# A change to a kernel

A Trainium2 kernel in raw Bass. Each change is traced through the code before it is run; then its result is given, and at the end why.

## The inputs

The reference program's inputs, by name, type and shape:

~~~text
x: float32 [4, 128, 128, 128]
L0_conv_A_kernel: float32 [128, 7, 7]
L0_conv_B_kernel: float32 [128, 7, 7]
L0_conv_gate_A_kernel: float32 [128, 7, 7]
L0_conv_gate_B_kernel: float32 [128, 7, 7]
L0_conv_W_out: float32 [128, 128]
L0_conv_b_out: float32 [128]
L1_conv_wf0: float32 [128, 128]
L1_conv_uf0: float32 [128, 128]
L1_conv_bf0: float32 [128]
L1_conv_wf1: float32 [128, 128]
L1_conv_uf1: float32 [128, 128]
L1_conv_bf1: float32 [128]
L1_conv_wi: float32 [128, 128]
L1_conv_ui: float32 [128, 128]
L1_conv_bi: float32 [128]
L1_conv_wo: float32 [128, 128]
L1_conv_uo: float32 [128, 128]
L1_conv_bo: float32 [128]
L1_conv_wc: float32 [128, 128]
L1_conv_uc: float32 [128, 128]
L1_conv_bc: float32 [128]
~~~

## The kernel

This version passes the check below. Parts that the changes do not touch are left out, as marked.

~~~python
from contextlib import ExitStack
import numpy as np
import concourse.bass as bass
from concourse import mybir
F32 = mybir.dt.float32
F16 = mybir.dt.float16
BF16 = mybir.dt.bfloat16
I32 = mybir.dt.int32
ALU = mybir.AluOpType
ACT = mybir.ActivationFunctionType
P = 128
B, HW, C = 4, 128, 128
T = 8
NT = HW // T
TILES = NT * NT
PH = T * T
K = 7
HALO = K // 2
UP, TP = NT + 2, NT + 1
PLANE = UP * TP
XP = NT * TP + NT
XROW = XP + 1
GC = 4
G = C // GC
GN_EPS = 1e-5
SCAN_EPS = 1e-6
STEPS = 8
PLAIN = 1.0 - 0.5 ** STEPS
SROWS = HW + T - 1
DIAGS = 2 * HW - 1
GATES = ("f0", "f1", "i", "o", "c")
NSIG = 4
NG = len(GATES)
W_EXP = 13
EXPONENT = 0x7F800000
TINY = 2.0 ** -100
CORNER = 2 * K - 1
SLOTS = 4
CONV_RING = 3
STAT_AHEAD = 2
TAP_GROUPS = (3, 5, 7, 9, 11, 13, 15)
W_MAX_GROUP = 17
def hold(engine, sem, value, held):
    engine.wait_ge(sem, value)
    engine.sem_inc(held, 1)
def kept_buffers(nc, ctx):
    def sb(name, shape, dtype=F32):
        return ctx.enter_context(nc.sbuf_tensor(name, shape, dtype))
    return {
        "kernels": sb("kernels", [P, 2, K * K]),
        "tap_sum": sb("tap_sum", [P, 1]),
        "corner_conv": sb("corner_conv", [P, K, K * B]),
        "bias": sb("gate_bias", [P, NG]),
        "ps_scale": sb("ps_scale", [P, 1]),
        "w_split": sb("gate_w_split", [P, 2, 2, NG, P], F16),
        "w_bias": sb("gate_w_bias", [P, NSIG * P], BF16),
    }
def stage1(nc, keep, x_tiles, toeplitz, corner_x, corner_kernels, lstm_w, lstm_b, lstm_b_row, conv_out, stats_out):
    with ExitStack() as ctx:
        def sb(name, shape):
            return ctx.enter_context(nc.sbuf_tensor(name, shape, F32))
        def sem(name):
            return ctx.enter_context(nc.semaphore(name))
        x_in = [sb(f"x_in{s}", [P, GC, B, PLANE]) for s in range(SLOTS)]
        toep = [sb(f"toep{s}", [P, GC, 2, P]) for s in range(SLOTS)]
        gate = [sb(f"gate{s}", [P, B * TILES]) for s in range(2)]
        prod = [sb(f"prod{s}", [P, 2, B * TILES]) for s in range(2)]
        soft = [sb(f"soft{s}", [P, 2 * B * TILES]) for s in range(2)]
        all_ones = sb("all_ones", [P, P])
        bn = sb("bn", [P, B, 6])
        mv = sb("mv", [P, B, 2])
        dev = sb("dev", [P, B])
        ssq = sb("ssq", [P, B])
        var_eps = [sb(f"var_eps{s}", [P, B]) for s in range(2)]
        minus_half = sb("minus_half", [P, B])
        shift_scale = [sb(f"shift_scale{s}", [P, 2, B]) for s in range(SLOTS)]
        corner = sb("corner", [P, CORNER, CORNER * B])
        w = sb("gate_w", [P, 2 * NG * P])
        w_abs = sb("gate_w_abs", [P, 2 * NG * P])
        w_max = sb("w_max", [P, 4])
        w_scale = sb("w_scale", [P, 1])
        bias_row = sb("gate_bias_row", [P, NSIG * P])
        bias_rest = sb("gate_bias_rest", [P, 2, NSIG * P])
        bias_bf = ctx.enter_context(nc.sbuf_tensor("gate_bias_bf", [P, 3, NSIG * P], BF16))
        conv_ps = [ctx.enter_context(nc.psum_tensor(f"conv_ps{r}", [P, B * TILES], F32)) for r in range(CONV_RING)]
        mean_ps = ctx.enter_context(nc.psum_tensor("mean_ps", [P, 512], F32))
        ssq_ps = ctx.enter_context(nc.psum_tensor("ssq_ps", [P, 512], F32))
        x_loaded = [sem(f"x_loaded{s}") for s in range(SLOTS)]
        toep_loaded = [sem(f"toep_loaded{s}") for s in range(SLOTS)]
        conv_stored = [sem(f"conv_stored{s}") for s in range(2)]
        stats_stored = [sem(f"stats_stored{s}") for s in range(SLOTS)]
        ones_set = sem("ones_set")
        half_set = sem("half_set")
        held = sem("held")
        bn_done = sem("bn_done")
        part_mean = sem("part_mean")
        sum_mean = sem("sum_mean")
        dev_step = sem("dev_step")
        part_ssq = sem("part_ssq")
        sum_ssq = sem("sum_ssq")
        var_ready = sem("var_ready")
        rstd_ready = sem("rstd_ready")
        normed = sem("normed")
        conv_done = sem("conv_done")
        gate_done = sem("gate_done")
        prod_done = sem("prod_done")
        abs_done = sem("abs_done")
        exp_done = sem("exp_done")
        log_done = sem("log_done")
        soft_done = sem("soft_done")
        corner_loaded = sem("corner_loaded")
        w_loaded = sem("w_loaded")
        prepared = sem("prepared")
        w_part_max = sem("w_part_max")
        w_all_max = sem("w_all_max")
        block = ctx.enter_context(nc.Block())
        @block.sync
        def _(sp):
            def load(g):
                s = g % SLOTS
                used = GC * B * PLANE
                for half in range(2):
                    skip = half * (TP + 1)
                    src = x_tiles[g].rearrange("p c t -> p (c t)")[:, skip:used]
                    sp.dma_start(x_in[s][half * PH:(half + 1) * PH].rearrange("p c b t -> p (c b t)")[:, 0:used - skip],
                                 src).then_inc(x_loaded[s], 16)
                sp.dma_start(toep[s][:].rearrange("k c r m -> k (c r m)"), toeplitz[g]).then_inc(toep_loaded[s], 16)
            def store(g):
                s = g % SLOTS
                sp.wait_ge(rstd_ready, g + 1)
                sp.dma_start(stats_out[g:g + 1], shift_scale[s][0:1].rearrange("p k b -> p k b")
                             ).then_inc(stats_stored[s], 16)
                sp.wait_ge(soft_done, g + 1)
                sp.dma_start(conv_out[g * 2:g * 2 + 2].rearrange("q p t -> p q t"),
                             soft[g % 2][:].rearrange("p (q t) -> p q t", q=2)).then_inc(conv_stored[g % 2], 16)
            for g in range(2):
                load(g)
            sp.dma_start(corner[:], corner_x).then_inc(corner_loaded, 16)
            sp.dma_start(keep["kernels"][:], corner_kernels).then_inc(corner_loaded, 16)
            for g in range(2, SLOTS):
                load(g)
            sp.dma_start(w[:], lstm_w).then_inc(w_loaded, 16)
            sp.dma_start(keep["bias"][:], lstm_b).then_inc(w_loaded, 16)
            sp.dma_start(bias_row[:], lstm_b_row.partition_broadcast(P)).then_inc(w_loaded, 16)
            for g in range(G):
                if g + SLOTS < G:
                    sp.wait_ge(conv_done, GC * (g + 1))
                    load(g + SLOTS)
                if g >= 1:
                    store(g - 1)
            store(G - 1)
            for s in range(SLOTS):
                sp.wait_ge(stats_stored[s], 16 * (G // SLOTS))
            for s in range(2):
                sp.wait_ge(conv_stored[s], 16 * (G // 2))
        @block.gpsimd
        def _(pool):
            pool.memset(minus_half[:], -0.5).then_inc(half_set, 1)
            pool.wait_ge(half_set, 1)
            for g in range(G):
                s = g % SLOTS
                pool.wait_ge(var_ready, g + 1)
                if g >= SLOTS:
                    pool.wait_ge(stats_stored[s], 16 * (g // SLOTS))
                pool.tensor_tensor(shift_scale[s][:, 1, :], var_eps[g % 2][:], minus_half[:], ALU.pow
                                   ).then_inc(rstd_ready, 1)
                hold(pool, rstd_ready, g + 1, held)
                for b in range(B):
                    xs = x_in[s][:, :, b, 0:XP]
                    op = pool.tensor_scalar(xs, xs, shift_scale[s][:, 0, b:b + 1], shift_scale[s][:, 1, b:b + 1],
                                            ALU.add, ALU.mult)
                op.then_inc(normed, 1)
                if g == W_MAX_GROUP:
                    hold(pool, w_part_max, 1, held)
                    pool.partition_all_reduce(w_max[:, 1:2], w_max[:, 0:1], P, bass.bass_isa.ReduceOp.max
                                              ).then_inc(w_all_max, 1)
        @block.tensor
        def _(pe):
            def sum_of_means(g):
                pe.wait_ge(part_mean, g + 1)
                pe.matmul(mean_ps[:, 0:B], all_ones[:], mv[:, :, 0], start=True, stop=True).then_inc(sum_mean, 1)
            def sum_of_squares(g):
                pe.wait_ge(part_ssq, g + 1)
                pe.matmul(ssq_ps[:, 0:B], all_ones[:], ssq[:], start=True, stop=True).then_inc(sum_ssq, 1)
            def channel(g, c):
                m = g * GC + c
                if m >= CONV_RING:
                    pe.wait_ge(prod_done, m - CONV_RING + 1)
                for bb in range(0, B, 2):
                    for right in range(2):
                        rhs = tiles_of(x_in[g % SLOTS], c, bb, right)
                        mm = pe.matmul(conv_ps[m % CONV_RING][:, bb * TILES:(bb + 2) * TILES],
                                       toep[g % SLOTS][:, c, right, :], rhs, start=(right == 0), stop=(right == 1))
                mm.then_inc(conv_done, 1)
            pe.wait_ge(ones_set, 1)
            for g in range(STAT_AHEAD):
                sum_of_means(g)
                sum_of_squares(g)
            for g in range(G):
                pe.wait_ge(normed, g + 1)
                pe.wait_ge(toep_loaded[g % SLOTS], 16 * (g // SLOTS + 1))
                channel(g, 0)
                channel(g, 1)
                channel(g, 2)
                if g + STAT_AHEAD < G:
                    sum_of_means(g + STAT_AHEAD)
                channel(g, 3)
                if g + STAT_AHEAD < G:
                    sum_of_squares(g + STAT_AHEAD)
        @block.scalar
        def _(act):
            def sigmoid(g, c):
                m = g * GC + c
                main = slice(c % 2 * PH, c % 2 * PH + PH)
                other = slice(PH - c % 2 * PH, P - c % 2 * PH)
                act.wait_ge(conv_done, m + 1)
                act.activation(gate[c // 2][main], conv_ps[m % CONV_RING][other], ACT.Sigmoid).then_inc(gate_done, 1)
            def exp_log(g):
                act.preload_act_table_set("natural_log_exp_and_others")
                act.wait_ge(abs_done, g + 1)
                act.activation(soft[g % 2][:], soft[g % 2][:], ACT.Exp, scale=-1.0).then_inc(exp_done, 1)
                act.wait_ge(exp_done, g + 1)
                act.activation(soft[g % 2][:], soft[g % 2][:], ACT.Ln, bias=1.0).then_inc(log_done, 1)
            act.preload_act_table_set("sigmoid_and_others")
            for g in range(G):
                sigmoid(g, 0)
                sigmoid(g, 1)
                if g:
                    exp_log(g - 1)
                    act.preload_act_table_set("sigmoid_and_others")
                sigmoid(g, 2)
                sigmoid(g, 3)
            exp_log(G - 1)
        @block.vector
        def _(dve):
            def part_means(g):
                s = g % SLOTS
                dve.wait_ge(x_loaded[s], 32 * (g // SLOTS + 1))
                for b in range(B):
                    half = x_in[s][:, :, b, 0:NT * TP].rearrange("p c (u t) -> p c u t", t=TP)
                    op = dve.bn_stats(bn[:, b, :], half[:, :, 0:NT:2, 0:NT])
                op.then_inc(bn_done, 1)
                dve.wait_ge(bn_done, g + 1)
                for b in range(B):
                    op = dve.bn_aggr(mv[:, b, :], bn[:, b, :])
                op.then_inc(part_mean, 1)
            def part_squares(g):
                s = g % SLOTS
                dve.wait_ge(sum_mean, g + 1)
                if g >= SLOTS:
                    dve.wait_ge(normed, g - SLOTS + 1)
                    dve.wait_ge(stats_stored[s], 16 * (g // SLOTS))
                dve.tensor_scalar(shift_scale[s][:, 0, :], mean_ps[:, 0:B], -1.0 / P, None, ALU.mult
                                  ).then_inc(dev_step, 1)
                dve.wait_ge(dev_step, 3 * g + 1)
                dve.tensor_tensor(dev[:], mv[:, :, 0], shift_scale[s][:, 0, :], ALU.add).then_inc(dev_step, 1)
                dve.wait_ge(dev_step, 3 * g + 2)
                dve.tensor_tensor(dev[:], dev[:], dev[:], ALU.mult).then_inc(dev_step, 1)
                dve.wait_ge(dev_step, 3 * g + 3)
                dve.tensor_tensor(ssq[:], dev[:], mv[:, :, 1], ALU.add).then_inc(part_ssq, 1)
            def variance(g):
                dve.wait_ge(sum_ssq, g + 1)
                if g >= 2:
                    dve.wait_ge(rstd_ready, g - 1)
                dve.tensor_scalar(var_eps[g % 2][:], ssq_ps[:, 0:B], 1.0 / P, GN_EPS, ALU.mult, ALU.add
                                  ).then_inc(var_ready, 1)
            def multiply(g, c):
                m = g * GC + c
                main = slice(c % 2 * PH, c % 2 * PH + PH)
                dve.wait_ge(gate_done, m + 1)
                dve.tensor_tensor(prod[g % 2][main, c // 2], conv_ps[m % CONV_RING][main], gate[c // 2][main], ALU.mult
                                  ).then_inc(prod_done, 1)
            def flat(g):
                return prod[g % 2][:].rearrange("p q t -> p (q t)")
            def absolute(g):
                dve.wait_ge(prod_done, GC * (g + 1))
                if g >= 2:
                    dve.wait_ge(conv_stored[g % 2], 16 * (g // 2))
                dve.tensor_scalar(soft[g % 2][:].bitcast(I32), flat(g).bitcast(I32), 0x7FFFFFFF, None,
                                  ALU.bitwise_and).then_inc(abs_done, 1)
            def softplus(g):
                dve.wait_ge(log_done, g + 1)
                dve.scalar_tensor_tensor(out=soft[g % 2][:], in0=flat(g), scalar=0.0, in1=soft[g % 2][:],
                                         op0=ALU.max, op1=ALU.add).then_inc(soft_done, 1)
            chained = [0]
            def chain(op):
                chained[0] += 1
                op.then_inc(prepared, 1)
                dve.wait_ge(prepared, chained[0])
            def corner_taps(p):
                acc = keep["corner_conv"]
                if p == 0:
                    dve.wait_ge(corner_loaded, 32)
                    dve.tensor_reduce(keep["tap_sum"][:], keep["kernels"][:, 1, :], mybir.AxisListType.X, ALU.add)
                for q in range(K):
                    src = corner[:, K - 1 - p:2 * K - 1 - p, (K - 1 - q) * B:(2 * K - 1 - q) * B]
                    tap = keep["kernels"][:, 1, p * K + q:p * K + q + 1]
                    if p == q == 0:
                        chain(dve.tensor_scalar(acc[:], src, tap, None, ALU.mult))
                    else:
                        chain(dve.scalar_tensor_tensor(out=acc[:], in0=src, scalar=tap, in1=acc[:],
                                                       op0=ALU.mult, op1=ALU.add))
            def largest_weights():
                dve.wait_ge(w_loaded, 48)
                chain(dve.tensor_scalar(w_abs[:].bitcast(I32), w[:].bitcast(I32), 0x7FFFFFFF, None, ALU.bitwise_and))
                dve.tensor_reduce(w_max[:, 0:1], w_abs[:], mybir.AxisListType.X, ALU.max).then_inc(w_part_max, 1)
                dve.memset(keep["w_bias"][:], 0.0)
            def weight_scale():
                dve.wait_ge(w_all_max, 1)
                chain(dve.tensor_scalar(w_max[:, 2:3], w_max[:, 1:2], TINY, None, ALU.max))
                chain(dve.tensor_scalar(w_max[:, 3:4].bitcast(I32), w_max[:, 2:3].bitcast(I32), EXPONENT, None,
                                        ALU.bitwise_and))
                chain(dve.reciprocal(w_max[:, 2:3], w_max[:, 3:4]))
                chain(dve.tensor_scalar(w_scale[:], w_max[:, 2:3], 2.0 ** W_EXP, None, ALU.mult))
                chain(dve.tensor_scalar(keep["ps_scale"][:], w_max[:, 3:4], 2.0 ** -W_EXP, None, ALU.mult))
            def split_weights():
                chain(dve.tensor_scalar(w[:], w[:], w_scale[:, 0:1], None, ALU.mult))
                hi, lo = (keep["w_split"][:, q].rearrange("p a g m -> p (a g m)") for q in range(2))
                chain(dve.tensor_copy(hi, w[:]))
                chain(dve.tensor_tensor(lo, w[:], hi, ALU.subtract))
            def split_bias():
                chain(dve.tensor_scalar(bias_row[:], bias_row[:], w_scale[:, 0:1], None, ALU.mult))
                chain(dve.tensor_copy(bias_bf[:, 0], bias_row[:]))
                chain(dve.tensor_tensor(bias_rest[:, 0], bias_row[:], bias_bf[:, 0], ALU.subtract))
                chain(dve.tensor_copy(bias_bf[:, 1], bias_rest[:, 0]))
                chain(dve.tensor_tensor(bias_rest[:, 1], bias_rest[:, 0], bias_bf[:, 1], ALU.subtract))
                chain(dve.tensor_copy(bias_bf[:, 2], bias_rest[:, 1]))
                for q in range(3):
                    row = slice(32 * q, 32 * q + 1)
                    op = dve.tensor_copy(keep["w_bias"][row, :], bias_bf[row, q])
                chain(op)
            def extra(g):
                if g in TAP_GROUPS:
                    corner_taps(TAP_GROUPS.index(g))
                elif g == W_MAX_GROUP:
                    largest_weights()
                elif g == W_MAX_GROUP + 4:
                    weight_scale()
                elif g == W_MAX_GROUP + 5:
                    split_weights()
                elif g == W_MAX_GROUP + 6:
                    split_bias()
            dve.memset(all_ones[:], 1.0).then_inc(ones_set, 1)
            for g in range(STAT_AHEAD):
                part_means(g)
                part_squares(g)
                variance(g)
            for g in range(G):
                multiply(g, 0)
                if g + STAT_AHEAD < G:
                    part_means(g + STAT_AHEAD)
                multiply(g, 1)
                extra(g)
                if g:
                    softplus(g - 1)
                multiply(g, 2)
                if g + STAT_AHEAD < G:
                    part_squares(g + STAT_AHEAD)
                multiply(g, 3)
                absolute(g)
                if g + STAT_AHEAD < G:
                    variance(g + STAT_AHEAD)
            softplus(G - 1)
def tiles_of(x, c, b, right):
    rows = x[:, c, b:b + 2, right * TP:(right + NT) * TP].rearrange("p b (u t) -> p b u t", t=TP)
    return rows[:, :, :, 0:NT]
CHUNK = T // 2
CHUNKS = 2 * T
RING = 4
BANKS = 4
UNITS = CHUNKS * CHUNK // 2
S_LEN = (T - 1) * 2 * HW + T - 1 + HW * HW
def corner_phases(chunk):
    i, half = divmod(chunk, 2)
    if i <= HALO:
        th, row = 0, i + HALO
    elif i >= T - HALO:
        th, row = NT - 1, i - (T - HALO)
    else:
        return None
    if half == 0:
        return th, row, 0, HALO, HALO + 1, 0
    return th, row, 1, 0, HALO, NT - 1
def stage2(nc, keep, ln, conv, stats, x_res, w_out, b_out, group_mean, x2_skewed, x2_last):
    with ExitStack() as ctx:
        def sb(name, shape):
            return ctx.enter_context(nc.sbuf_tensor(name, shape, F32))
        def sem(name):
            return ctx.enter_context(nc.semaphore(name))
        h_in = [sb(f"h_in{s}", [P, CHUNK, TILES]) for s in range(RING)]
        x_in = [sb(f"xr_in{s}", [P, CHUNK * TILES]) for s in range(RING)]
        skewed = [sb("skewed0", [P, S_LEN]), x2_last]
        w_raw = sb("w_raw", [P, P])
        w_plain = sb("w_plain", [P, P])
        eps_col = sb("eps_col", [P, 1])
        b_col = sb("b_col", [P, 1])
        bias = sb("bias2", [P, 1])
        gn = sb("gn", [P, 2, B])
        shift = sb("shift", [P, B])
        zed = sb("zed", [P, K * K * B])
        cc = sb("cc", [P, K * K * B])
        cc4 = sb("cc4", [P, K * K * B])
        factor = sb("factor", [P, K, K, B])
        avg = sb("avg", [P, P])
        bn = sb("bn2", [P, B, UNITS, 6])
        mv = sb("mv2", [P, B, 2])
        dev = sb("dev2", [P, B])
        var_eps = sb("var_eps2", [P, B])
        minus_half = sb("minus_half2", [P, B])
        ps = [ctx.enter_context(nc.psum_tensor(f"y_ps{s}", [P, 2 * TILES], F32)) for s in range(BANKS)]
        small_ps = ctx.enter_context(nc.psum_tensor("small_ps", [P, 512], F32))
        small_loaded = sem("small_loaded")
        gn_loaded = sem("gn_loaded")
        h_loaded = [sem(f"h_loaded{s}") for s in range(RING)]
        x_loaded = [sem(f"xr_loaded{s}") for s in range(RING)]
        stored = [sem(f"skewed_stored{s}") for s in range(2)]
        weights_ready = sem("weights_ready")
        bias_ps = sem("bias_ps")
        prep = sem("prep")
        corner_gate = sem("corner_gate")
        corner_sig = sem("corner_sig")
        corner_a = sem("corner_a")
        factor_ready = sem("factor_ready")
        held = sem("held2")
        patch = sem("patch")
        patched = sem("patched")
        y_done = sem("y_done")
        y_used = sem("y_used")
        folded = sem("folded")
        stat_ps = sem("stat_ps")
        stat_step = sem("stat_step2")
        var_ready = sem("var_ready2")
        ln_ready = sem("ln_ready")
        acc = keep["corner_conv"]
        block = ctx.enter_context(nc.Block())
        GRANT = 2 * RING
        IMAGES = 2
        TURNS = B // IMAGES
        def patches_before(chunk):
            return sum(corner_phases(c) is not None for c in range(chunk))
        PATCHES = patches_before(CHUNKS)
        @block.sync
        def _(sp):
            for q in range(2):
                sp.dma_start(gn[:, q, :], stats[:, q, :].unsqueeze(1).broadcast_to([G, GC, B])
                             ).then_inc(gn_loaded, 16)
            sp.dma_start(w_raw[:], w_out).then_inc(small_loaded, 16)
            sp.dma_start(avg[:], group_mean).then_inc(small_loaded, 16)
            sp.dma_start(b_col[:], b_out).then_inc(small_loaded, 16)
            with sp.Fori(0, TURNS) as turn:
                for image in range(IMAGES):
                    b = turn * IMAGES + image
                    for chunk in range(CHUNKS):
                        s = chunk % RING
                        sp.wait_ge(y_used, (b * CHUNKS + chunk) * 2 + (GRANT - 2 * RING + 2))
                        sp.dma_start(h_in[s][:], conv[:, chunk * CHUNK:(chunk + 1) * CHUNK, bass.ds(b, 1), :]
                                     .rearrange("c j b t -> c (j b) t")).then_inc(h_loaded[s], 16)
                        sp.dma_start(x_in[s][:], x_res[bass.ds(b, 1), :, chunk * CHUNK * TILES:(chunk + 1) * CHUNK * TILES]
                                     .rearrange("b c t -> (b c) t")).then_inc(x_loaded[s], 16)
        @block.tensor
        def _(pe):
            pe.wait_ge(weights_ready, 1)
            pe.matmul(small_ps[:, 0:1], w_plain[:], eps_col[:], start=True, stop=True).then_inc(bias_ps, 1)
            with pe.Fori(0, TURNS) as turn:
                for image in range(IMAGES):
                    for chunk in range(CHUNKS):
                        n = (turn * IMAGES + image) * CHUNKS + chunk
                        if corner_phases(chunk) is None:
                            pe.wait_ge(h_loaded[chunk % RING],
                                       ((turn * IMAGES + image) * (CHUNKS // RING) + chunk // RING + 1) * 16)
                        else:
                            pe.wait_ge(patched, (turn * IMAGES + image) * PATCHES + patches_before(chunk) + 1)
                        for half in range(2):
                            bank = (2 * chunk + half) % BANKS
                            pe.wait_ge(y_used, 2 * n + (half + 1 + GRANT - BANKS))
                            pe.matmul(ps[bank][:], w_plain[:], h_in[chunk % RING][:, 2 * half:2 * half + 2, :],
                                      start=True, stop=True).then_inc(y_done, 1)
            pe.wait_ge(stat_step, 1)
            pe.matmul(small_ps[:, 4:4 + B], avg[:], mv[:, :, 0], start=True, stop=True).then_inc(stat_ps, 1)
            pe.wait_ge(stat_step, 5)
            pe.matmul(small_ps[:, 8:8 + B], avg[:], dev[:], start=True, stop=True).then_inc(stat_ps, 1)
        @block.gpsimd
        def _(pool):
            pool.memset(minus_half[:], -0.5)
            pool.wait_ge(factor_ready, 1)
            with pool.Fori(0, TURNS) as turn:
                for image in range(IMAGES):
                    b = turn * IMAGES + image
                    for chunk in range(CHUNKS):
                        s = chunk % RING
                        phases = corner_phases(chunk)
                        if phases is None:
                            continue
                        hold(pool, h_loaded[s], (b * (CHUNKS // RING) + chunk // RING + 1) * 16, held)
                        th, row, j0, col, count, tw = phases
                        k = 2 * (b * PATCHES + patches_before(chunk))
                        cell = h_in[s][:, j0:j0 + count, (th + tw) % NT * NT + th]
                        fac = factor[:, row, col:col + count, bass.ds(b, 1)].rearrange("p k b -> p (k b)")
                        pool.tensor_scalar(cell, cell, SCAN_EPS, None, ALU.add).then_inc(patch, 1)
                        pool.wait_ge(patch, k + 1)
                        pool.tensor_tensor(cell, cell, fac, ALU.mult).then_inc(patch, 1)
                        hold(pool, patch, k + 2, held)
                        pool.tensor_scalar(cell, cell, SCAN_EPS, None, ALU.subtract).then_inc(patched, 1)
            pool.wait_ge(var_ready, 1)
            pool.tensor_tensor(ln[:, 1, :], var_eps[:], minus_half[:], ALU.pow).then_inc(ln_ready, 1)
            pool.wait_ge(ln_ready, 1)
        @block.scalar
        def _(act):
            act.wait_ge(corner_gate, 1)
            act.activation(zed[:], acc[:].rearrange("p i j -> p (i j)"), ACT.Sigmoid).then_inc(corner_sig, 1)
            act.wait_ge(corner_a, 1)
            a = acc[:].rearrange("p i j -> p (i j)")
            act.activation(zed[:], a, ACT.Sigmoid)
            act.activation(cc[:], a, ACT.Sigmoid, scale=-1.0).then_inc(corner_sig, 1)
            for b in range(B):
                image = b % IMAGES
                act.wait_ge(y_used, GRANT + (b + 1) * UNITS)
                rows = skewed[image][:, 0:(HW + T - 1) * HW].rearrange("p (r t i) -> p r t i", t=NT, i=T)
                for k in range(T - 1):
                    op = act.copy(rows[:, k, :, k + 1:T], rows[:, HW + k, :, k + 1:T])
                op.then_inc(folded, 1)
                act.wait_ge(folded, b + 1)
                if b == B - 1:
                    break
                for q in range(4):
                    r0, r1 = q * HW // 4, (q + 1) * HW // 4
                    act.dma_start(x2_skewed[:, b, r0:r1, :].rearrange("c r i -> c (r i)"),
                                  skewed[image][:, r0 * HW:r1 * HW]).then_inc(stored[image], 16)
            for image, images in enumerate((2, 1)):
                act.wait_ge(stored[image], 16 * 4 * (images + 1))
        @block.vector
        def _(dve):
            steps = [0]
            def chain(op):
                steps[0] += 1
                op.then_inc(prep, 1)
                dve.wait_ge(prep, steps[0])
# ... lines 538 to 564 left out
            chain(dve.tensor_tensor(bias[:], small_ps[:, 0:1], b_col[:], ALU.add))
            def target(image, chunk, half, j):
                i, jj = chunk // 2, chunk % 2 * CHUNK + 2 * half + j
                start = (i + jj) * HW + i
                return skewed[image][:, start:start + HW * HW].rearrange("p (u r t i) -> p u r t i", r=T, t=NT, i=T)
            def bank_stats(b, image, chunk, half):
                src = target(image, chunk, half, 0)[:, :, 0:2, :, 0]
                unit = 2 * chunk + half
                out = bn[:, bass.ds(b, 1), unit, :].rearrange("p b s -> p (b s)")
                dve.bn_stats(out, src)
            with dve.Fori(0, TURNS) as turn:
                for image in range(IMAGES):
                    b = turn * IMAGES + image
                    dve.wait_ge(stored[image], turn * 64 + 64)
                    for chunk in range(CHUNKS):
                        s = chunk % RING
                        dve.wait_ge(x_loaded[s], (b * (CHUNKS // RING) + chunk // RING + 1) * 16)
                        for half in range(2):
                            unit = 2 * chunk + half
                            dve.wait_ge(y_done, b * UNITS + unit + 1)
                            for j in range(2):
                                out = target(image, chunk, half, j)[:, :, 0, :, 0]
                                at = (2 * half + j) * TILES
                                op = dve.scalar_tensor_tensor(
                                    out=out, in0=ps[unit % BANKS][:, j * TILES:(j + 1) * TILES].rearrange(
                                        "p (u t) -> p u t", t=NT),
                                    scalar=bias[:, 0:1],
                                    in1=x_in[s][:, at:at + TILES].rearrange("p (u t) -> p u t", t=NT),
                                    op0=ALU.add, op1=ALU.add)
                            op.then_inc(y_used, 1)
# ... lines 595 to 614 left out
ROWS = 8
X2_SLOTS = 2
NORM_ROW = 3
SPLIT_SLOTS = 4
AHEAD = 3
MERGED = 10
DIRECT = 72
GRID = 1.5 * 2.0 ** 13
BIAS_ROWS = 65
def diagonal(d):
    return max(0, d - (HW - 1)), HW - abs(HW - 1 - d)
def lstm_steps():
    steps, before, last = [], [], {}
    for d in range(DIAGS):
        n = diagonal(d)[1]
        for b0, b1 in [(0, B)] if n <= MERGED else [(0, B // 2), (B // 2, B)]:
            before.append(max(last[b] for b in range(b0, b1)) if d else None)
            steps.append((d, b0, b1))
            for b in range(b0, b1):
                last[b] = len(steps) - 1
    return steps, before
def stage3(nc, prepared, ln, x2_skewed, x2_last, out):
    steps, before = lstm_steps()
    last_step_of = {d: k for k, (d, _, _) in enumerate(steps)}
    blocks = [(d0, min(ROWS, DIAGS - d0)) for d0 in range(0, DIAGS, ROWS)]
    with ExitStack() as ctx:
        def sb(name, shape, dtype=F32):
            return ctx.enter_context(nc.sbuf_tensor(name, shape, dtype))
        def sem(name):
            return ctx.enter_context(nc.semaphore(name))
# ... lines 645 to 659 left out
        ps = [ctx.enter_context(nc.psum_tensor(f"gates_ps{s}", [P, NG + 1, 2 * HW], F32)) for s in range(2)]
# ... lines 661 to 672 left out
        A_STEP, A_SIG, A_CAND, A_TANH = 3, 1, 2, 3
        C_STEP, C_KEPT, C_PAIR, C_CELL = 4, 1, 3, 4
        H_STEP, H_OUT, H_HI, H_LO = 3, 1, 2, 3
        def packed(t, k):
            d, b0, b1 = steps[k]
            cols = (b1 - b0) * diagonal(d)[1]
            if len(t.shape) == 3:
                return t[:, :, 0:cols].rearrange("p g (b n) -> p g b n", b=b1 - b0)
            return t[:, 0:cols].rearrange("p (b n) -> p b n", b=b1 - b0)
        def columns(t, k):
            d, b0, b1 = steps[k]
            return t[:, 0:(b1 - b0) * diagonal(d)[1]]
        def x_row(k):
            d, b0, b1 = steps[k]
            i0, n = diagonal(d)
            return xhat[d // ROWS % 2][:, d % ROWS, b0:b1, i0:i0 + n]
        def x_half(k, half):
            d, b0, b1 = steps[k]
            i0, n = diagonal(d)
            return x_split[:, d % SPLIT_SLOTS, half, b0:b1, i0:i0 + n]
        def summed(k):
            d = steps[k][0] + 1
            return d < DIAGS and not MERGED < diagonal(d)[1] <= DIRECT
        def sums_through(k):
            return sum(summed(q) for q in range(k + 1))
        def alternate(k):
            return k + 1 < len(steps) and before[k + 1] is not None and before[k + 1] < k
        block = ctx.enter_context(nc.Block())
        def span(blk):
            d0, rows = blocks[blk]
            if d0 < HW:
                return 0, d0 + rows
            return d0 - (HW - 1), HW
        @block.sync
        def _(sp):
            def load(blk):
                d0, rows = blocks[blk]
                c0, c1 = span(blk)
                s = blk % X2_SLOTS
                if blk >= X2_SLOTS:
                    sp.wait_ge(out_stored[s], 16 * ROWS * (blk // X2_SLOTS))
                r0 = d0 % HW
                for b in range(B - 1):
                    sp.dma_start(x2[s][:, 0:rows, b, c0:c1], x2_skewed[:, b, r0:r0 + rows, c0:c1]
                                 ).then_inc(x2_loaded[s], 16)
                last = x2_last[:, r0 * HW:(r0 + rows) * HW].rearrange("p (r i) -> p r i", i=HW)
                sp.dma_start(x2[s][:, 0:rows, B - 1, c0:c1], last[:, :, c0:c1]).then_inc(x2_loaded[s], 16)
            load(0)
            load(1)
            for blk, (d0, rows) in enumerate(blocks):
                for d in range(d0, d0 + rows):
                    i0, n = diagonal(d)
                    sp.wait_ge(out_added, last_step_of[d] + 1)
                    with nc.allow_non_contiguous_dma(reason="the first and last diagonals are one cell"):
                        sp.dma_start(out[:, d % HW, :, i0:i0 + n], x2[blk % X2_SLOTS][:, d - d0, :, i0:i0 + n]
                                     ).then_inc(out_stored[blk % X2_SLOTS], 16)
                if blk + X2_SLOTS < len(blocks):
                    load(blk + X2_SLOTS)
            for s in range(X2_SLOTS):
                stores = sum(rows for blk, (_, rows) in enumerate(blocks) if blk % X2_SLOTS == s)
                sp.wait_ge(out_stored[s], 16 * stores)
        @block.gpsimd
        def _(pool):
            def normalise(blk):
                d0, rows = blocks[blk]
                c0, c1 = span(blk)
                pool.wait_ge(x2_loaded[blk % X2_SLOTS], 16 * B * (blk // X2_SLOTS + 1))
                if blk >= 2:
                    pool.wait_ge(x_lo_ready, last_step_of[(blk - 1) * ROWS - 1] + 1)
                for b in range(B):
                    op = pool.tensor_scalar(xhat[blk % 2][:, 0:rows, b, c0:c1], x2[blk % X2_SLOTS][:, 0:rows, b, c0:c1],
                                            ln[:, 0, b:b + 1], ln[:, 1, b:b + 1], ALU.add, ALU.mult)
                op.then_inc(xhat_ready, 1)
            normalise(0)
            for k, (d, b0, b1) in enumerate(steps):
                blk, row = divmod(d, ROWS)
                i0, n = diagonal(d)
                if row == NORM_ROW and b0 == 0 and blk + 1 < len(blocks):
                    normalise(blk + 1)
                x = x2[blk % X2_SLOTS][:, row, b0:b1, i0:i0 + n]
                pool.wait_ge(h_done, H_STEP * k + H_OUT)
                pool.tensor_tensor(x, x, h[d % 2][:, b0:b1, 1 + i0:1 + i0 + n], ALU.add).then_inc(out_added, 1)
        @block.tensor
        def _(pe):
            pe.wait_ge(states_clear, 1)
            for k, (d, b0, b1) in enumerate(steps):
                i0, n = diagonal(d)
                gate_ps = {g: packed(ps[k % 2][:, q, :], k) for q, g in enumerate(GATES)}
                def product(g, part, w_half, rhs, start=False, stop=False):
                    return pe.matmul(gate_ps[g], w_split[:, w_half, part, GATES.index(g), :], rhs,
                                     start=start, stop=stop, skip_group_check=True)
                if k >= 2:
                    pe.wait_ge(act_done, A_STEP * (k - 2) + A_CAND)
                for q, g in enumerate(GATES[:NSIG]):
                    pe.matmul(columns(ps[k % 2][:, q, :], k), w_bias[0:BIAS_ROWS, q * P:(q + 1) * P],
                              columns(ones[0:BIAS_ROWS], k), start=(q % 2 == 0), stop=False, skip_group_check=True)
                pe.wait_ge(x_lo_ready, k + 1)
                x_hi, x_lo = x_half(k, 0), x_half(k, 1)
                for g in GATES:
                    product(g, 0, 0, x_hi, start=(g == "c"))
                    product(g, 0, 0, x_lo)
                    product(g, 0, 1, x_hi)
                prev = h_split[(d + 1) % 2]
                if before[k] is not None:
                    pe.wait_ge(h_done, H_STEP * before[k] + H_HI)
                up, left = ([prev[:, half, b0:b1, i0 + q:i0 + q + n] for half in range(2)] for q in range(2))
                summing = before[k] is not None and summed(before[k])
                cells_of = {"f0": [up], "f1": [left], "i": [up, left], "o": [up, left], "c": [up, left]}
                direct = ("f0", "f1") if summing else ("f0", "f1", "i", "o", "c")
                for g in direct:
                    for hi, _ in cells_of[g]:
                        product(g, 1, 0, hi)
                        product(g, 1, 1, hi)
                if before[k] is not None:
                    pe.wait_ge(h_done, H_STEP * before[k] + H_LO)
                for g in direct:
                    for _, lo in cells_of[g]:
                        done = product(g, 1, 0, lo, stop=(lo is cells_of[g][-1][1]))
                    if g in ("o", "c"):
                        done.then_inc(gates_done, 1)
                if summing:
                    pe.wait_ge(sums_done, sums_through(before[k]))
                    hi, lo = hsum[:, 0, b0:b1, i0:i0 + n], hsum[:, 1, b0:b1, i0:i0 + n]
                    for g in ("i", "o", "c"):
                        product(g, 1, 0, hi)
                        product(g, 1, 1, hi)
                        done = product(g, 1, 0, lo, stop=True)
                        if g != "i":
                            done.then_inc(gates_done, 1)
        @block.scalar
        def _(act):
            def x_high(k):
                act.wait_ge(xhat_ready, steps[k][0] // ROWS + 1)
                act.copy(x_half(k, 0), x_row(k)).then_inc(x_hi_ready, 1)
            act.preload_act_table_set("sigmoid_and_others")
            for k in range(AHEAD):
                x_high(k)
            for k, (d, b0, b1) in enumerate(steps):
                i0, n = diagonal(d)
                s = k % 2
                if k >= 2:
                    act.wait_ge(h_done, H_STEP * (k - 2) + H_OUT)
                act.wait_ge(gates_done, 2 * k + 1)
                cols = (b1 - b0) * n
                act.activation(gates[s][:, :, 0:cols], ps[s][:, 0:NSIG, 0:cols], ACT.Sigmoid,
                               scale=ps_scale[:, 0:1]).then_inc(act_done, 1)
                act.wait_ge(gates_done, 2 * k + 2)
                act.activation(columns(cand[s], k), columns(ps[s][:, NSIG, :], k), ACT.Tanh,
                               bias=bias[:, NSIG:NSIG + 1], scale=ps_scale[:, 0:1]).then_inc(act_done, 1)
                if k + AHEAD < len(steps):
                    x_high(k + AHEAD)
                act.wait_ge(cell_done, C_STEP * k + C_CELL)
                act.activation(packed(tanh_c[s], k), cell[d % 2][:, b0:b1, 1 + i0:1 + i0 + n], ACT.Tanh
                               ).then_inc(act_done, 1)
        @block.vector
        def _(dve):
            def x_low(k):
                dve.wait_ge(x_hi_ready, k + 1)
                dve.tensor_tensor(x_half(k, 1), x_row(k), x_half(k, 0), ALU.subtract).then_inc(x_lo_ready, 1)
            for t in (h[0], h[1], cell[0], cell[1], h_split[0], h_split[1], hsum):
                dve.memset(t[:], 0.0)
            dve.memset(ones[:], 1.0).then_inc(states_clear, 1)
            for k in range(AHEAD):
                x_low(k)
            def kept_parts(k):
                d, b0, b1 = steps[k]
                i0, n = diagonal(d)
                dve.wait_ge(act_done, A_STEP * k + A_SIG)
                up = cell[(d + 1) % 2][:, b0:b1, i0:i0 + n]
                up_left = bass.AP(up.tensor, up.offset, [up.ap[0], [1, 2], *up.ap[1:]])
                dve.tensor_tensor(packed(kept[k % 2], k), packed(gates[k % 2][:, 0:2], k), up_left, ALU.mult
                                  ).then_inc(cell_done, 1)
            def kept_sums(k):
                dve.wait_ge(cell_done, C_STEP * k + C_KEPT)
                dve.tensor_tensor(columns(kept_sum[k % 2], k), columns(kept[k % 2][:, 0], k),
                                  columns(kept[k % 2][:, 1], k), ALU.add).then_inc(cell_done, 1)
            def new_part(k):
                dve.wait_ge(act_done, A_STEP * k + A_CAND)
                dve.tensor_tensor(columns(new[k % 2], k), columns(gates[k % 2][:, 2], k), columns(cand[k % 2], k),
                                  ALU.mult).then_inc(cell_done, 1)
            def cells(k):
                d, b0, b1 = steps[k]
                i0, n = diagonal(d)
                dve.wait_ge(cell_done, C_STEP * k + C_PAIR)
                dve.tensor_tensor(cell[d % 2][:, b0:b1, 1 + i0:1 + i0 + n], packed(kept_sum[k % 2], k),
                                  packed(new[k % 2], k), ALU.add).then_inc(cell_done, 1)
            def h_and_its_high(k):
                d, b0, b1 = steps[k]
                i0, n = diagonal(d)
                here = slice(1 + i0, 1 + i0 + n)
                dve.wait_ge(act_done, A_STEP * k + A_TANH)
                if d >= 2:
                    dve.wait_ge(out_added, last_step_of[d - 2] + 1)
                dve.tensor_tensor(h[d % 2][:, b0:b1, here], packed(gates[k % 2][:, 3], k), packed(tanh_c[k % 2], k),
                                  ALU.mult).then_inc(h_done, 1)
                if d + 1 < DIAGS:
                    dve.wait_ge(h_done, H_STEP * k + H_OUT)
                    dve.tensor_scalar(h_split[d % 2][:, 0, b0:b1, here], h[d % 2][:, b0:b1, here], GRID, GRID,
                                      ALU.add, ALU.subtract).then_inc(h_done, 1)
            def h_low(k):
                d, b0, b1 = steps[k]
                i0, n = diagonal(d)
                here = slice(1 + i0, 1 + i0 + n)
                if d + 1 < DIAGS:
                    dve.wait_ge(h_done, H_STEP * k + H_HI)
                    dve.tensor_tensor(h_split[d % 2][:, 1, b0:b1, here], h[d % 2][:, b0:b1, here],
                                      h_split[d % 2][:, 0, b0:b1, here], ALU.subtract).then_inc(h_done, 1)
            def h_sums(k):
                d, b0, b1 = steps[k]
                if summed(k):
                    j0, m = diagonal(d + 1)
                    split = h_split[d % 2]
                    dve.wait_ge(h_done, H_STEP * k + H_LO)
                    dve.tensor_tensor(hsum[:, :, b0:b1, j0:j0 + m], split[:, :, b0:b1, j0:j0 + m],
                                      split[:, :, b0:b1, 1 + j0:1 + j0 + m], ALU.add).then_inc(sums_done, 1)
            kept_parts(0)
            for k, (d, _, _) in enumerate(steps):
                if diagonal(d)[1] > MERGED:
                    new_part(k)
                    kept_sums(k)
                else:
                    kept_sums(k)
                    new_part(k)
                cells(k)
                if k + AHEAD < len(steps):
                    x_low(k + AHEAD)
                h_and_its_high(k)
                h_low(k)
                if alternate(k):
                    kept_parts(k + 1)
                    h_sums(k)
                else:
                    h_sums(k)
                    if k + 1 < len(steps):
                        kept_parts(k + 1)
def build(nc, out, x_tiles, toeplitz, x_res, corner_x, corner_kernels, w_out, b_out, group_mean, lstm_w, lstm_b, lstm_b_row):
    conv = nc.dram_tensor("conv_scratch", (G * 2, P, B * TILES), F32, kind="Internal").ap()
    stats = nc.dram_tensor("stats_scratch", (G, 2, B), F32, kind="Internal").ap()
    x2_skewed = nc.dram_tensor("x2_scratch", (C, B - 1, HW, HW), F32, kind="Internal").ap()
    with ExitStack() as ctx:
        ln = ctx.enter_context(nc.sbuf_tensor("ln", [P, 2, B], F32))
        kept = kept_buffers(nc, ctx)
        stage1(nc, kept, x_tiles, toeplitz, corner_x, corner_kernels, lstm_w, lstm_b, lstm_b_row, conv, stats)
        x2_last = ctx.enter_context(nc.sbuf_tensor("skewed_last", [P, S_LEN], F32))
        stage2(nc, kept, ln, conv.rearrange("q (h ph) (b t) -> (q h) ph b t", h=2, b=B), stats, x_res,
               w_out, b_out, group_mean, x2_skewed, x2_last)
        stage3(nc, kept, ln, x2_skewed, x2_last, out)
def skew_index():
    u, th = np.meshgrid(np.arange(UP), np.arange(TP), indexing="ij")
    return th % NT, (u - th) % NT
def skewed_tiles(x):
    shifted = np.roll(x, (HALO, HALO), (1, 2)).reshape(B, NT, T, NT, T, C)
    th, tw = skew_index()
    tiles = shifted[:, th, :, tw]
    tiles = tiles.reshape(UP, TP, B, T, T, G, GC).transpose(5, 3, 4, 6, 2, 0, 1)
    return np.ascontiguousarray(tiles.reshape(G, PH, GC * B, PLANE))
def toeplitz_of(main, gate):
    out = np.zeros((C, 2, T, T, 2, 2, T, T), main.dtype)
    for down in range(2):
        for i in range(T):
            for io in range(T):
                p = io + 2 * HALO - (T * down + i)
                if not 0 <= p < K:
                    continue
                for right in range(2):
                    for j in range(T):
                        for jo in range(T):
                            q = jo + 2 * HALO - (T * right + j)
                            if 0 <= q < K:
                                out[0::2, down, i, j, right, 0, io, jo] = main[0::2, p, q]
                                out[0::2, down, i, j, right, 1, io, jo] = gate[0::2, p, q]
                                out[1::2, down, i, j, right, 0, io, jo] = gate[1::2, p, q]
                                out[1::2, down, i, j, right, 1, io, jo] = main[1::2, p, q]
    return np.ascontiguousarray(out.reshape(G, GC, P, 2 * P).swapaxes(1, 2).reshape(G, P, GC * 2 * P))
def skewed_residual(x):
    th, tw = skew_index()
    tiles = x.reshape(B, NT, T, NT, T, C)[:, th[:NT, :NT], :, tw[:NT, :NT]]
    return np.ascontiguousarray(tiles.transpose(2, 5, 3, 4, 0, 1).reshape(B, C, PH * TILES))
def corner_region(x):
    at = np.arange(-2 * HALO, 2 * HALO + 1) % HW
    return np.ascontiguousarray(x[:, at][:, :, at].transpose(3, 1, 2, 0).reshape(C, CORNER, CORNER * B))
def unskew(out):
    i = np.arange(HW)
    r = (i[:, None] + i[None, :]) % HW
    return np.ascontiguousarray(out[:, r, :, i[:, None]].transpose(3, 0, 1, 2))
def kernel(**inputs):
    import concourse.bacc as bacc
    from concourse.bass_utils import run_bass_kernel_spmd
    a = {k: np.asarray(v) for k, v in inputs.items()}
    c0, c1 = "L0_conv_", "L1_conv_"
    arrays = {
        "x_tiles": skewed_tiles(a["x"]),
        "toeplitz": toeplitz_of(a[c0 + "B_kernel"], a[c0 + "gate_B_kernel"]),
        "x_res": skewed_residual(a["x"]),
        "corner_x": corner_region(a["x"]),
        "corner_kernels": np.stack([a[c0 + k].reshape(C, K * K) for k in ("A_kernel", "gate_A_kernel")], 1),
        "w_out": a[c0 + "W_out"],
        "b_out": a[c0 + "b_out"].reshape(C, 1),
        "group_mean": np.kron(np.eye(G, dtype=np.float32), np.full((GC, GC), 1.0 / GC, np.float32)),
        "lstm_w": np.stack([np.stack([a[c1 + k + g] for g in GATES], 1) for k in "wu"], 1).reshape(C, -1),
        "lstm_b": np.stack([a[c1 + "b" + g] for g in GATES], 1),
        "lstm_b_row": np.stack([a[c1 + "b" + g] for g in GATES[:NSIG]]).reshape(-1),
    }
    arrays = {k: np.ascontiguousarray(v) for k, v in arrays.items()}
    nc = bacc.Bacc("TRN2", target_bir_lowering=False, num_devices=1)
    args = {k: nc.dram_tensor(k, v.shape, mybir.dt.from_np(v.dtype), kind="ExternalInput").ap()
            for k, v in arrays.items()}
    out = nc.dram_tensor("out", (C, HW, B, HW), F32, kind="ExternalOutput").ap()
    build(nc, out, **args)
    r = run_bass_kernel_spmd(nc, [arrays], core_ids=[0])
    return unskew(r.results[0]["out"])
~~~

## The check

Each version is built for the chip and then run in the instruction-level simulator with its race detector on. The run must end, and the outputs must be finite and agree with the reference within bounds. A version can fail by a data race, a semaphore race, a deadlock, NaN or inf, wrong values, a read of memory that it has not written, or a refusal by the build. The simulator fills memory that was never written with NaN and refuses most reads of bytes that still belong to an earlier tile. The race detector takes semaphore waits and drains, with what follows from them, as order. Queue order serves between TensorE's matmuls and transposes, except in the row-tile case below; on another engine it does not order a compute instruction's write after an earlier compute instruction's read, whatever the distance. It also counts as data races, when nothing orders them, two engines on one PSUM bank and 32-partition quadrant, reads included; two matmuls from different row tiles of one tiling mode into one bank and quadrant; and two Pool instructions in which different Q7 cores both read or both write the same 16 partitions, the cores being counted from each operand's start partition. A wait on an engine's compute instruction covers its earlier compute instructions. Most reads of SBUF or PSUM bytes last written under another tensor's name are refused, padding included.

## Change 1, to the kernel above

~~~diff
--- before.py
+++ after.py
@@ -61,7 +61,7 @@
             return ctx.enter_context(nc.sbuf_tensor(name, shape, F32))
         def sem(name):
             return ctx.enter_context(nc.semaphore(name))
-        x_in = [sb(f"x_in{s}", [P, GC, B, PLANE]) for s in range(SLOTS)]
+        x_in = [sb(f"x_in{s}", [P, GC, B, XROW]) for s in range(SLOTS)]
         toep = [sb(f"toep{s}", [P, GC, 2, P]) for s in range(SLOTS)]
         gate = [sb(f"gate{s}", [P, B * TILES]) for s in range(2)]
         prod = [sb(f"prod{s}", [P, 2, B * TILES]) for s in range(2)]
@@ -118,12 +118,7 @@
         def _(sp):
             def load(g):
                 s = g % SLOTS
-                used = GC * B * PLANE
-                for half in range(2):
-                    skip = half * (TP + 1)
-                    src = x_tiles[g].rearrange("p c t -> p (c t)")[:, skip:used]
-                    sp.dma_start(x_in[s][half * PH:(half + 1) * PH].rearrange("p c b t -> p (c b t)")[:, 0:used - skip],
-                                 src).then_inc(x_loaded[s], 16)
+                sp.dma_start(x_in[s][:].rearrange("p c b t -> p (c b t)"), x_tiles[g]).then_inc(x_loaded[s], 16)
                 sp.dma_start(toep[s][:].rearrange("k c r m -> k (c r m)"), toeplitz[g]).then_inc(toep_loaded[s], 16)
             def store(g):
                 s = g % SLOTS
@@ -235,7 +230,7 @@
         def _(dve):
             def part_means(g):
                 s = g % SLOTS
-                dve.wait_ge(x_loaded[s], 32 * (g // SLOTS + 1))
+                dve.wait_ge(x_loaded[s], 16 * (g // SLOTS + 1))
                 for b in range(B):
                     half = x_in[s][:, :, b, 0:NT * TP].rearrange("p c (u t) -> p c u t", t=TP)
                     op = dve.bn_stats(bn[:, b, :], half[:, :, 0:NT:2, 0:NT])
@@ -351,12 +346,12 @@
                     part_means(g + STAT_AHEAD)
                 multiply(g, 1)
                 extra(g)
+                if g + STAT_AHEAD < G:
+                    part_squares(g + STAT_AHEAD)
+                multiply(g, 2)
+                multiply(g, 3)
                 if g:
                     softplus(g - 1)
-                multiply(g, 2)
-                if g + STAT_AHEAD < G:
-                    part_squares(g + STAT_AHEAD)
-                multiply(g, 3)
                 absolute(g)
                 if g + STAT_AHEAD < G:
                     variance(g + STAT_AHEAD)
@@ -924,8 +919,11 @@
     shifted = np.roll(x, (HALO, HALO), (1, 2)).reshape(B, NT, T, NT, T, C)
     th, tw = skew_index()
     tiles = shifted[:, th, :, tw]
-    tiles = tiles.reshape(UP, TP, B, T, T, G, GC).transpose(5, 3, 4, 6, 2, 0, 1)
-    return np.ascontiguousarray(tiles.reshape(G, PH, GC * B, PLANE))
+    tiles = tiles.reshape(UP, TP, B, T, T, G, GC).transpose(5, 3, 4, 6, 2, 0, 1).reshape(G, PH, GC * B, PLANE)
+    out = np.zeros((G, 2, PH, GC * B, XROW), x.dtype)
+    for half in range(2):
+        out[:, half, :, :, 0:XP] = tiles[..., half * (TP + 1):half * (TP + 1) + XP]
+    return out.reshape(G, P, GC * B * XROW)
 def toeplitz_of(main, gate):
     out = np.zeros((C, 2, T, T, 2, 2, T, T), main.dtype)
     for down in range(2):
~~~

### Trace

1. Hunks in order.
 - `x_in` shrinks from `[P, GC, B, PLANE]` to `[P, GC, B, XROW]`.
 - `load(g)` issues one x DMA where it issued two, so `x_loaded[s]` rises by 16 per load instead of 32.
 - `part_means` waits for `16 * (g // SLOTS + 1)`.
 - In the DVE loop, `part_squares(g + STAT_AHEAD)` moves ahead of `multiply(g, 2)`, and `softplus(g - 1)` moves from before `multiply(g, 2)` to after `multiply(g, 3)`. This touches `prod`, `soft`, `dev`, `ssq`, `mean_ps` and `shift_scale`.
 - The host `skewed_tiles` builds both halves itself, with row length XROW.

2. Shapes. NT = 16, TP = 17, UP = 18, PLANE = 306, XP = 16·17+16 = 288, XROW = 289. The host slice for half 1 is 18:306, exactly 288 wide; half 0 is 0:288. The result is `(G, 128, 16*289)`, with half as the outer partition index, so partitions 0–63 hold half 0 and 64–127 half 1. The old flat load shifted half 1 by TP+1 = 18 elements, so element t of a plane held source t+18; the new rows hold the same. Column 288 is zero on the host and is loaded. The destination flattens to 16·289 columns, which match.

3. Do the readers fit a 289-element row? `part_means` takes 0:272. Pool takes 0:XP = 0:288. `tiles_of` with right = 1 slices 17:289, which ends at XROW, and keeps columns 0:16 of each 17, so its last element read is 17+15·17+15 = 287. All reads are normalised and in bounds. The buffer shrinks, so space is no issue.

4. Counts on `x_loaded[s]`. One DMA gives 16; trip g = 0 waits 16, g = 4 waits 32, g = 31 waits 16·8 = 128. A later load on the slot follows `sp.wait_ge(conv_done, GC * (g + 1))`, which comes after `normed` and thus after the `part_means` that waited. One increment stream per wait value: clean.

5. Can the moved `part_squares` deadlock? In trip g it waits `sum_mean >= g+3`. PE issues `sum_of_means(g+2)` after `channel(g, 2)`, m = 4g+2, which waits `prod_done >= 4g`: met by the previous trip. `part_mean` g+3 was given just before in the same trip. `normed >= g-1` and `stats_stored` for group g-2 need `rstd_ready` g-1 and SP past `store(g-3)`, which needs `softplus(g-3)`, run in trip g-2. No cycle.

6. Can the moved `softplus` deadlock? ACT runs `exp_log(g-1)` between `sigmoid(g, 1)` and `sigmoid(g, 2)`, waiting for `abs_done >= g`, given at the end of trip g-1, and for its own `exp_done >= g`. `multiply(g, 2)` and `multiply(g, 3)` need sigmoids, not `softplus`. `absolute(g)` waits `conv_stored` of group g-2, hence `softplus(g-2)` from trip g-1. It progresses.

7. Statistics buffers. `dev`, `ssq` and `mv` from the previous group are closed by `variance(g+1)`, which waits `sum_ssq >= g+2`: that PE instruction follows `part_ssq` g+2, the last DVE op on them. `mean_ps` is rewritten only after `part_mean`, issued behind that wait. The new place of `part_squares` keeps both orders.

8. Now `prod`, which has two slots. `softplus(g)` reads `in0=flat(g)`, all of `prod[g % 2]`. `multiply(g+2, 0)` writes `prod[g % 2][main, 0]`. Both are on DVE, and the check does not order a DVE write after an earlier DVE read by queue position. What wait lies between the two?
 In the old order, `softplus(0)` came in trip 1 before `multiply(1, 2)`. `absolute(1)` then waited `prod_done >= 8`, an increment by `multiply(1, 3)`, later than `softplus(0)`, and a wait on a compute instruction covers the earlier compute instructions of its engine. That closed the read.
 In the new order, trip 1 runs `multiply(1, 3)`, `softplus(0)`, `absolute(1)`, `variance(3)`, and then trip 2 starts with `multiply(2, 0)`. The wait `prod_done >= 8` now concerns an instruction ahead of `softplus(0)` and says nothing about it.

9. Other waits after `softplus(0)` and before `multiply(2, 0)`'s write:
 - `absolute(1)`: g = 1, so `if g >= 2` skips `conv_stored`.
 - `variance(3)`: `sum_ssq >= 4` and `rstd_ready >= 2`. The PE sum follows `part_ssq` 4, from `part_squares(3)`, ahead of `softplus(0)`; PE behind it has reached `channel(1, 3)`, which waited `prod_done >= 5`. Pool's `rstd_ready` 2 rests on `variance(1)`.
 - `multiply(2, 0)`: `gate_done >= 9`. `sigmoid(2, 0)` waits `conv_done >= 9`, and ACT before it has waited `abs_done >= 1` in `exp_log(0)`, which is `absolute(0)`. `channel(2, 0)`, m = 8, waits `prod_done >= 6` (through `multiply(1, 1)`), `normed >= 3` (from `variance(2)` in trip 0) and `toep_loaded[2] >= 16`, loaded at the start.
 None descends from `softplus(0)` or a later DVE instruction. `soft_done` reaches only SP, whose `store(0)` raises `conv_stored[0]`, first awaited in `absolute(2)`, after the write.

10. Does a middle trip differ? At trip g-1, `absolute(g-1)` waits `conv_stored` of group g-3, which follows `softplus(g-3)`, one short. In the groups with extras, the `chain` waits sit in `extra`, ahead of `softplus`. `multiply(g, 0)` again needs `prod_done >= 4g-2` only. The gap repeats every trip. The VectorE page of the Trainium skill describes a per-op pipeline drain but says it is no data-visibility fence, and the check takes semaphore waits as order, so nothing supplies the missing edge.

11. Remaining buffers. `soft[g % 2]` is rewritten by `absolute(g)` after `conv_stored` of g-2, whose DMA followed `softplus(g-2)`. `gate[0]` is rewritten by `sigmoid(g, 0)` behind `prod_done >= 4g-2`, which covers `multiply(g-1, 0)` and `multiply(g-1, 1)`. `conv_ps` banks rest on `prod_done` as before. These hold.

12. Weighing: layout, counts and liveness all hold, and values in queue order would be right. The one fault is the unordered write-after-read on `prod[0]` between `softplus(0)` and `multiply(2, 0)`, present on every schedule because no wait chain exists. The forecast is a data race, first met at the start of trip 2.

Verdict before the run: it fails with a data race (chance of passing: 6 in 100).

### Result

The version failed with a data race.

~~~text
RaceCondition: Single-core race (core 0)
WRITE(prod0) without proper synchronization with prior op READ(prod0) which is DVE instruction #62, but this WRITE is only synchronized with DVE instructions through #61.
Prior Instruction I-1957 : DVE TensorScalarPtr wait:S[log_done]>=1 out=[dt.float32@soft0_set:[[2048, 128], [1, 2048]]] in=[dt.float32@prod0_set:[[2048, 128], [1, 2048]], 0, dt.float32@soft0_set:[[2048, 128], [1, 2048]]] op0=AluOpType.max reverse0=False op1=AluOpType.add reverse1=False apply_transpose=False is_tensor_scalar_addr=False is_scalar_tensor_tensor=True is_tensor_tensor_scan=False negate_second_output=False  update:S[soft_done]++1
Current Instruction I-1964 : DVE TensorTensor wait:S[gate_done]>=9 out=[dt.float32@prod0_set:[[2048, 64], [1, 1024]]] in=[dt.float32@conv_ps2_set:[[1024, 64], [1, 1024]], dt.float32@gate0_set:[[1024, 64], [1, 1024]]] op=AluOpType.mult  update:S[prod_done]++1
~~~

## Trying a fix

Steps 8 to 10 found it. The READ is `softplus(0)`, DVE #62, raising `soft_done` to 1; the WRITE is `multiply(2, 0)`, waiting `gate_done` >= 9 and ordered only through #61, one short. A wait on `soft_done` before `multiply(g, 0)` supplies the edge and keeps the new order.

~~~diff
--- before.py
+++ after.py
@@ -342,4 +342,6 @@
                 variance(g)
             for g in range(G):
+                if g >= 2:
+                    dve.wait_ge(soft_done, g - 1)
                 multiply(g, 0)
                 if g + STAT_AHEAD < G:
~~~

`softplus(g - 2)` raises `soft_done` to g - 1 in trip g - 1, so the wait covers it and the earlier `absolute(g - 2)` before any of the four products overwrites the slot. It needs only `log_done` g - 1, which `softplus` already awaited, so no cycle forms. Later `soft_done` increments are issued behind the wait. No space is added. A second fault hidden in later trips remains possible, but the statistics, `soft` and `x_in` orders recount cleanly. Chance of passing: 92 in 100.

The patched version passed the check.

The pass confirms that the added wait orders every later reuse of `prod` too, under the check; the patched version was not run on a chip. The patch cures the fault and keeps the whole change. It gives up only issuing `multiply(g, 0)` before `softplus(g - 2)` has completed. A wait for `soft_done` >= g at the end of trip g would also serve, since the DVE issues nothing between that place and the next trip's `multiply`. No hunk was tested alone.

## Why change 1 failed

The deciding rule comes from the check's text: on the DVE, queue order does not place a compute instruction's write after an earlier compute instruction's read, and a wait on a compute instruction covers the engine's earlier compute instructions. Before the change, `absolute(g)`'s wait on `prod_done` named `multiply(g, 3)`, which stood behind `softplus(g - 1)`, and so protected the slot.

On a chip harm is unlikely. The skill calls VectorE strict FIFO, and its measured stale cases are reads after writes, removed by one intervening DVE op; here `absolute(1)` and `variance(3)` lie between.

The trace in hindsight. Step 8 decided it by naming the pair of instructions and the wait that stopped covering the read. Step 9 shows that no other path helps; recounted, its values for `gate_done`, `sum_ssq`, `rstd_ready` and `prod_done` agree with the code.

The patched version keeps the new load, the 16-per-load counts and both moves, so the closings of steps 2 to 7 and 11 hold under the check. Step 3 is wrong in saying that all reads are normalised: `part_means` reads the raw values, from which the statistics come, and Pool normalises them afterwards. Its bounds hold. No second fault showed. The claim in step 10 that the gap repeats in later trips was not shown by a run, since the check stopped at the first, but the arithmetic supports it from trip 2 on. No step rested on left-out lines.

To carry over. When an instruction is moved past the one whose semaphore a later wait counts, check which reads and writes that wait used to cover: here the wait on `prod_done` protected a double-buffered slot only while `softplus` stood before the last `multiply`.
